# A change to a kernel

A Trainium2 kernel in Tile for eight cores. Each change is traced through the code before it is run; then its result is given, and at the end why.

## The kernel

This version passes the check below.

~~~python
import numpy as np
import ml_dtypes
import concourse.bass as bass
from concourse import mybir
from concourse.libnrt import PhysicalAddress, physical_to_logical_core_id
from concourse.replica_groups import get_dma_mask_from_physical
BF = mybir.dt.bfloat16
F32 = mybir.dt.float32
ALU = mybir.AluOpType
ACTF = mybir.ActivationFunctionType
AX = mybir.AxisListType
ET = mybir.EngineType
EPS = 1e-5
S = 32
CH = ((0, 128), (128, 128), (256, 96))
def input_shard_spec():
    return {}
def _tables():
    c = np.zeros((128, 512), np.float32)
    p = np.arange(128)
    c[:, 0:512] = np.repeat(np.arange(32) - 32, 16)[None, :]
    hit = (p[:, None] % 64) == (p[None, :] // 2)
    d = np.zeros((8, 128, 520), np.float32)
    d[:, :, 264:392] = 0.5 * hit
    d[:, :, 392:520] = np.where(p[None, :] % 2 == 0, 1.0, -1.0) * hit
    inv = 1.0 / 10000.0 ** (np.arange(0, 128, 2) / 128.0)
    for r in range(8):
        th = 2.0 * (p * 8 + r)[:, None] * inv[None, :]
        d[r, :, 0:64] = 0.5 * np.cos(th)
        d[r, :, 64:128] = -0.5 * np.cos(th)
        d[r, :, 128:192] = -0.5 * np.sin(th)
        d[r, :, 192:256] = -0.5 * np.sin(th)
        d[r, :, 256:264] = np.arange(8)[None, :] < r
    bf = ml_dtypes.bfloat16
    return c.astype(bf), d.astype(bf)
def _rank(arm):
    return arm.logical % 8
def _phys(arm):
    first = int(arm) % 128 - int(arm) % 8
    return {physical_to_logical_core_id(q, arm.node_id_4) % 8: q for q in range(first, first + 8)}
def kernel(tc, ins, outs):
    nc = tc.nc
    V, G, A, T, SP = nc.vector, nc.gpsimd, nc.scalar, nc.tensor, nc.sync
    out = outs[0]
    ctab, dtab = _tables()
    ctab_d = nc.inline_tensor(ctab, name="ctab")
    dtab_d = nc.inline_tensor(dtab, name="dtab")
    with tc.sbuf_pool(name="sb", bufs=1) as sb, tc.psum_pool(name="ps", bufs=1) as ps:
        def st(shape, name, dt=BF):
            return sb.tile(shape, dt, name=name)
        def pt(name, shape, tag, bufs, dt=F32):
            return ps.tile(shape, dt, name=name, tag=tag, bufs=bufs)
        x = [st([128, 256], "x%d" % k) for k in range(2)]
        ident = st([128, 128], "ident")
        ct = st([128, 512], "ct")
        gw = st([16, 256], "gw")
        gbq = st([128, 6], "gbq")
        brow = st([128, 768], "brow")
        win = st([128, 2, 768], "win")
        dtt = st([128, 520], "dtt")
        swg = st([128, 2, 352], "swg")
        swu = st([128, 2, 352], "swu")
        wg = st([128, 2, 2, 176], "wg")
        wu = st([128, 2, 2, 176], "wu")
        wd = st([88, 2, 2, 256], "wd")
        swd = st([128, 3, 256], "swd")
        wout = st([128, 2, 256], "wout")
        xr = [st([128, 8, 2, S], "xr%d" % e) for e in range(2)]
        mall = st([128, 8, 32], "mall")
        aall = st([128, 8, 6], "aall", F32)
        yr = [st([128, 2, 256], "yr%d" % e) for e in range(2)]
        om = [st([128, 256], "om%d" % k) for k in range(2)]
        oall = [st([128, 8, 256], "oall%d" % k) for k in range(2)]
        ustr_t = st([128, 128], "ustr")
        ustr = ustr_t[:]
        iota = ct[:, 0:512].rearrange("p (s e) -> p s e", e=16)
        with tc.manual_schedule(engines={ET.PE, ET.DVE, ET.Activation, ET.Pool, ET.SP}):
            ones_t = st([128, 128], "ones")
            ones = ones_t[:]
            V.memset(ones, 1.0)
            V.memset(brow[:], 0.0)
            mhalf = st([128, 4], "mhalf", F32)
            V.memset(mhalf[:], -0.5)
            xv = ins["L0_attn_X"].rearrange("k (p r) d -> r k p d", r=8)
            A.preload_act_table(ACTF.Silu)
            G.affine_select(ident[:], ones, [[-1, 128]], ALU.is_equal, 0.0, base=0, channel_multiplier=1)
            G.affine_select(ustr, ones, [[1, 128]], ALU.is_gt, 0.0, base=0, channel_multiplier=-1)
            with nc.allow_non_contiguous_dma("tiny column vectors"):
                G.dma_start(out=gbq[:, 0:2], in_=ins["L0_attn_gamma"].rearrange("(t p) -> p t", p=128))
                G.dma_start(out=gbq[:, 2:4], in_=ins["L0_attn_beta"].rearrange("(t p) -> p t", p=128))
            for arm in tc.SwitchCoreId([ET.SP, ET.Activation], n=128):
                r = _rank(arm)
                SP.dma_start(out=x[0][:], in_=xv[r, 0])
                A.dma_start(out=gw[:], in_=ins["L0_ffn_gate_w"][:, :])
                SP.dma_start(out=x[1][:], in_=xv[r, 1])
                A.dma_start(out=ct[:], in_=ctab_d[:, :])
                SP.dma_start(out=win[:], in_=ins["L0_attn_W_in"].rearrange("(t p) n -> p t n", p=128))
                A.dma_start(out=brow[0:1, 0:512], in_=ins["L0_attn_b_in"][256:768].rearrange("(o n) -> o n", o=1))
                SP.dma_start(out=wg[:], in_=ins["L0_ffn_w_gate"][2 * r:2 * r + 2].rearrange("e (p t) i -> p e t i", t=2))
                SP.dma_start(out=wu[:], in_=ins["L0_ffn_w_up"][2 * r:2 * r + 2].rearrange("e (p t) i -> p e t i", t=2))
                SP.dma_start(out=dtt[:], in_=dtab_d[r, :, :])
                SP.dma_start(out=wd[:], in_=ins["L0_ffn_w_down"][2 * r:2 * r + 2].rearrange("e (m p) n -> p e m n", p=88))
        with tc.manual_schedule(engines={ET.PE, ET.DVE, ET.Activation, ET.Pool, ET.SP}), \
                tc.collective(replica_groups=[list(range(8))], sems=8,
                              shared_outs=[xr[0][:], xr[1][:], mall[:], aall[:], yr[0][:], yr[1][:], oall[0][:], oall[1][:]]) as cc:
            def fill(dst, n, width):
                for _ in range(n):
                    T.matmul(dst[:, 0:width], ones, ones.unsqueeze(1).broadcast_to([128, width // 128, 128]) if width > 128 else ones[:, 0:width],
                             start=True, stop=True)
            wt = pt("warm", [128, 512], "mm", 4)
            fill(wt, 4, 512)
            fill(wt, 1, 128)
            xT = [st([128, 2, 128], "xT%d" % k) for k in range(2)]
            gT = st([128, 2, 16], "gT")
            bst = st([128, 2, 6], "bst", F32)
            mv = st([128, 2, 2], "mv", F32)
            vv = st([128, 2, 2], "vv", F32)
            rr = st([128, 2, 2], "rr", F32)
            lgs = st([128, 2, 16], "lgs", F32)
            m8 = st([128, 2, 8], "m8", F32)
            mask = st([128, 2, 16], "mask")
            xn = [st([128, 256], "xn%d" % k) for k in range(2)]
            xnn = [st([128, 256], "xnn%d" % k) for k in range(2)]
            base = [st([128, 256], "base%d" % k, F32) for k in range(2)]
            th = st([128, 16], "th", F32)
            nb = st([128, 1], "nb", F32)
            ex = st([128, 16], "ex", F32)
            em = st([128, 16], "em", F32)
            E4 = st([128, 1], "E4", F32)
            Z = st([128, 1], "Z", F32)
            den = st([128, 1], "den", F32)
            w = st([128, 16], "w")
            mtmp = st([128, 8, 16], "mtmp")
            mixf = st([128, 2, 128], "mixf", F32)
            def xpose(k):
                tp = pt("xTp", [128, 2, 128], "tr", 2, BF)
                for t in range(2):
                    T.transpose(tp[:, t, :], x[k][:, t * 128:(t + 1) * 128], ident[:])
                A.copy(xT[k][:], tp[:])
            def mean_var(k):
                V.bn_aggr(mv[:, k, :], bst[:, k, :])
            def var_eps(k):
                V.tensor_scalar(vv[:, k, 0:1], mv[:, k, 1:2], EPS, None, ALU.add)
                V.tensor_scalar(vv[:, k, 1:2], mv[:, k, 1:2], 1.0 + EPS, EPS * EPS, ALU.mult, ALU.add)
            V.bn_stats(bst[:, 0, :], x[0][:])
            xpose(0)
            gps = pt("gps", [128, 2, 16], "tr", 2, BF)
            for t in range(2):
                T.transpose(gps[:, t, :], gw[:, t * 128:(t + 1) * 128], ident[0:16, 0:16])
            mean_var(0)
            V.tensor_scalar(gT[:], gps[:], -0.5, None, ALU.mult)
            var_eps(0)
            for i in range(2):
                G.tensor_tensor(rr[:, 0, i:i + 1], vv[:, 0, i:i + 1], mhalf[:, 0:1], ALU.pow)
            lg = [pt("lg0", [128, 512], "sm", 2), None]
            def logits_mm(k, dst):
                for t in range(2):
                    T.matmul(dst, xT[k][:, t, :], gT[:, t, :], start=(t == 0), stop=(t == 1))
            fill(lg[0], 1, 256)
            for t in range(2):
                T.matmul(lg[0][:, 16:32], ones, gT[:, t, :], start=(t == 0), stop=(t == 1))
            logits_mm(0, lg[0][:, 0:16])
            xpose(1)
            sgs = st([128, 16], "sgs", F32)
            V.bn_stats(bst[:, 1, :], x[1][:])
            V.tensor_copy(sgs[:], lg[0][:, 16:32])
            mean_var(1)
            V.scalar_tensor_tensor(lgs[:, 0], sgs[:], mv[:, 0, 0:1], lg[0][:, 0:16], ALU.mult, ALU.subtract)
            V.tensor_scalar(vv[:, 1, 0:1], mv[:, 1, 1:2], EPS, None, ALU.add)
            V.max(m8[:, 0, :], lgs[:, 0, :])
            V.tensor_scalar(vv[:, 1, 1:2], mv[:, 1, 1:2], 1.0 + EPS, EPS * EPS, ALU.mult, ALU.add)
            V.tensor_tensor(mask[:, 0], lgs[:, 0], m8[:, 0, 3:4].broadcast_to([128, 16]), ALU.is_ge)
            G.tensor_tensor(rr[:, 1, :], vv[:, 1, :], mhalf[:, 0:2], ALU.pow)
            rk = pt("rk", [128, 512], "sm", 2)
            fill(rk, 3, 256)
            T.matmul(rk[:, 0:16], ustr, mask[:, 0, :], start=True, stop=True)
            lg[1] = pt("lg1", [128, 16], "sm", 2)
            logits_mm(1, lg[1][:])
            V.tensor_scalar(xn[0][:], x[0][:], mv[:, 0, 0:1], rr[:, 0, 0:1], ALU.subtract, ALU.mult)
            lrm = st([128, 16], "lrm")
            V.scalar_tensor_tensor(lrm[:], mask[:, 0], -float(S), rk[:, 0:16], ALU.mult, ALU.add)
            V.scalar_tensor_tensor(lgs[:, 1], sgs[:], mv[:, 1, 0:1], lg[1][:], ALU.mult, ALU.subtract)
            oh = st([128, S, 16], "oh")
            V.tensor_tensor(oh[:], lrm[:].unsqueeze(1).broadcast_to([128, S, 16]), iota, ALU.is_equal)
            V.tensor_scalar(xnn[0][:], x[0][:], mv[:, 0, 0:1], rr[:, 0, 1:2], ALU.subtract, ALU.mult)
            G.tensor_tensor(base[0][:], x[0][:], xn[0][:], ALU.add)
            V.tensor_scalar(xnn[1][:], x[1][:], mv[:, 1, 0:1], rr[:, 1, 1:2], ALU.subtract, ALU.mult)
            gbf = st([128, 6], "gbf", F32)
            V.tensor_copy(gbf[:, 0:4], gbq[:, 0:4])
            V.scalar_tensor_tensor(nb[:], m8[:, 0, 0:1], -1.0, rr[:, 0, 0:1], ALU.mult, ALU.mult)
            xs = [st([128, 8, 2, S], "xs%d" % e) for e in range(2)]
            for e in range(2):
                gp = [pt("gp%d%d" % (e, t), [128, 8, S], "mm", 4) for t in range(2)]
                if e == 0:
                    fill(gp[0][:].rearrange("p r s -> p (r s)"), 4, 256)
                for t in range(2):
                    T.matmul(gp[t][:], xn[0][:, t::2], oh[:, :, e::2].rearrange("p s r -> p r s"), start=True, stop=True)
                A.copy(xs[e][:, :, 0, :], gp[0][:])
                V.tensor_copy(xs[e][:, :, 1, :], gp[1][:])
                if e == 0:
                    V.memset(swg[0:1, 0, 0:1], 0.0)
                    SP.dma_start(out=swg[:], in_=ins["L0_ffn_sw_gate"].rearrange("(t p) n -> p t n", p=128))
                    SP.dma_start(out=swu[:], in_=ins["L0_ffn_sw_up"].rearrange("(t p) n -> p t n", p=128))
                    SP.dma_start(out=wout[:], in_=ins["L0_attn_W_out"].rearrange("(t p) n -> p t n", p=128))
                    SP.dma_start(out=swd[:, 0:2], in_=ins["L0_ffn_sw_down"][0:256].rearrange("(m p) n -> p m n", p=128))
                    SP.dma_start(out=swd[0:96, 2], in_=ins["L0_ffn_sw_down"][256:352])
                    SP.dma_start(out=brow[0:1, 512:768], in_=ins["L0_attn_b_out"].rearrange("(o n) -> o n", o=1))
                inc = cc.remote_dma_broadcast_einops(
                    xr[e][:].rearrange("p r t s -> p (r t s)"), xs[e][:].rearrange("p r t s -> p (r t s)"),
                    remote_sem=cc.sems[e], rearrange="R p (S f) -> S p (R f)")
                cc.wait_inc(cc.sems[e], inc, acquire=[xr[e][:]])
            xnT = st([128, 2, 2, 128], "xnT")
            xaT = st([128, 2, 2, 128], "xaT")
            xap = []
            for k in range(2):
                tp = pt("xap%d" % k, [128, 2, 128], "tr", 2, BF)
                xap.append(tp)
                for t in range(2):
                    T.transpose(tp[:, t], xnn[k][:, t * 128:(t + 1) * 128], ident[:])
            for t in range(2):
                A.activation(xaT[:, t, 0], xap[0][:, t], ACTF.Identity, scale=gbf[:, t:t + 1], bias=gbf[:, 2 + t:3 + t])
                V.tensor_scalar(xaT[:, t, 1], xap[1][:, t], gbf[:, t:t + 1], gbf[:, 2 + t:3 + t], ALU.mult, ALU.add)
            V.max(m8[:, 1, :], lgs[:, 1, :])
            V.tensor_scalar(xn[1][:], x[1][:], mv[:, 1, 0:1], rr[:, 1, 0:1], ALU.subtract, ALU.mult)
            V.tensor_tensor(mask[:, 1], lgs[:, 1], m8[:, 1, 3:4].broadcast_to([128, 16]), ALU.is_ge)
            inc = cc.remote_dma_broadcast_einops(
                mall[:].rearrange("p r f -> p (r f)"), mask[:].rearrange("p k e -> p (k e)"),
                remote_sem=cc.sems[2], repeat="R p f -> S p (R f)")
            cc.wait_inc(cc.sems[2], inc, acquire=[mall[:]])
            A.activation(th[:], lgs[:, 0], ACTF.Tanh, scale=rr[:, 0, 0:1], bias=nb[:, 0:1])
            def xnT_k(k):
                tp = pt("xnp", [128, 2, 128], "tr", 2, BF)
                for t in range(2):
                    T.transpose(tp[:, t], xn[k][:, t * 128:(t + 1) * 128], ident[:])
                V.tensor_copy(xnT[:, :, k], tp[:])
            kv = [st([128, 2, 2, 128], "kv%d" % k) for k in range(2)]
            ss = st([128, 2, 2], "ss", F32)
            sqj = st([128, 2, 2, 128], "sqj")
            Dt = [st([128, 3, 128], "Dt%d" % k) for k in range(2)]
            Gt = [st([128, 2, 128], "Gt%d" % k) for k in range(2)]
            ssq = st([128, 2], "ssq", F32)
            sden = st([128, 2], "sden")
            def rotcols(ap):
                return ap.rearrange("p (v h f j) -> p v h j f", v=2, h=2, j=2)[:, :, 0]
            def passcols(ap):
                return ap.rearrange("p (v h d) -> p v h d", v=2, h=2)[:, :, 1]
            def keyval_mm(k):
                kp = pt("kp%d" % k, [128, 2, 2, 128], "mm", 4)
                for h, sel in ((0, passcols), (1, rotcols)):
                    T.matmul(kp[:, h], ones, sel(brow[:, 0:512]), start=True, stop=False)
                    for t in range(2):
                        T.matmul(kp[:, h], xaT[:, t, k], sel(win[:, t, 256:768]), start=False, stop=(t == 1))
                return kp
            def square(k, v, kp):
                if v == 0:
                    A.activation(sqj[:, 0], kp[:, :, v, :], ACTF.Square, accum_out=ss[:, k, v:v + 1])
                else:
                    V.scalar_tensor_tensor(sqj[:, 1], kv[k][:, :, v, :], 1.0, kv[k][:, :, v, :], ALU.mult, ALU.mult, accum_out=ss[:, k, v:v + 1])
            def prods(k, E):
                E.tensor_tensor(Dt[k][:, 0:2], kv[k][:, :, 0], kv[k][:, :, 1], ALU.mult)
                for j in range(2):
                    E.tensor_tensor(Dt[k][:, 2, j * 64:(j + 1) * 64], kv[k][:, 1, 0, j * 64:(j + 1) * 64],
                                    kv[k][:, 1, 1, (1 - j) * 64:(2 - j) * 64], ALU.mult)
                E.tensor_tensor(Gt[k][:], Dt[k][:, 1:3], dtt[:, 0:256].rearrange("p (a b) -> p a b", a=2), ALU.mult)
            def norms(k):
                V.tensor_tensor(ssq[:, k:k + 1], ss[:, k, 0:1], ss[:, k, 1:2], ALU.mult)
                G.tensor_tensor(sden[:, k:k + 1], ssq[:, k:k + 1], mhalf[:, 0:1], ALU.pow)
            mid = [st([88, 2, 256], "mid%d" % e) for e in range(2)]
            sge = [st([88, 2, 256], "sge%d" % e) for e in range(2)]
            ys = [st([128, 2, 256], "ys%d" % e) for e in range(2)]
            def expert_up(e):
                pg = pt("epg%d" % e, [88, 2, 256], "mm", 4)
                pu = pt("epu%d" % e, [88, 2, 256], "mm", 4)
                for dst, w_ in ((pg, wg), (pu, wu)):
                    for m in range(2):
                        for t in range(2):
                            T.matmul(dst[:, m], w_[:, e, t, m * 88:(m + 1) * 88], xr[e][:, :, t, :].rearrange("p r (g s) -> p g r s", g=2),
                                     start=(t == 0), stop=(t == 1))
                return pg, pu
            def expert_act(e, pgu):
                A.activation(sge[e][:], pgu[0][:], ACTF.Silu)
                V.tensor_tensor(mid[e][:], sge[e][:], pgu[1][:], ALU.mult)
            def expert_down(e):
                yp = [pt("yp%d%d" % (e, g), [128, 256], "mm", 4) for g in range(2)]
                for g in range(2):
                    for m in range(2):
                        T.matmul(yp[g][:], mid[e][:, m, g * 128:(g + 1) * 128], wd[:, e, m, :], start=(m == 0), stop=(m == 1))
                A.copy(ys[e][:, 0], yp[0][:])
                V.tensor_copy(ys[e][:, 1], yp[1][:])
                inc = cc.remote_dma_broadcast_einops(
                    yr[e][:].rearrange("p g d -> p (g d)"), ys[e][:].rearrange("p g d -> p (g d)"),
                    remote_sem=cc.sems[3 + e], rearrange="R (S s) f -> S (s R) f")
                cc.wait_inc(cc.sems[3 + e], inc, acquire=[yr[e][:]])
            mids = st([128, 3, 256], "mids")
            sgs_ = st([128, 3, 256], "sgsh")
            def shared(c, tag="mm", bufs=4):
                c0, cn = CH[c]
                pgs = [pt("pgu%d%d" % (c, i), [128, 256], tag, bufs) for i in range(2)]
                for i, wt_ in ((0, swg), (1, swu)):
                    for t in range(2):
                        T.matmul(pgs[i][0:cn], wt_[:, t, c0:c0 + cn], xnT[:, t].rearrange("p k n -> p (k n)"), start=(t == 0), stop=(t == 1))
                A.activation(sgs_[0:cn, c], pgs[0][0:cn], ACTF.Silu)
                return pgs[1]
            def shared_mul(c, pu):
                cn = CH[c][1]
                V.tensor_tensor(mids[0:cn, c], sgs_[0:cn, c], pu[0:cn], ALU.mult)
            with nc.allow_non_contiguous_dma("tiny column vectors"):
                G.dma_start(out=gbq[:, 4:6], in_=ins["L0_attn_b_in"][0:256].rearrange("(t p) -> p t", p=128))
            G.tensor_tensor(base[1][:], x[1][:], xn[1][:], ALU.add)
            kp0 = keyval_mm(0)
            kp1 = keyval_mm(1)
            V.tensor_scalar(ex[:], th[:], -1.0, 1.0, ALU.mult, ALU.add)
            A.copy(kv[0][:], kp0[:])
            prods(0, G)
            square(0, 0, kp0)
            V.reciprocal(ex[:], ex[:])
            square(0, 1, kp0)
            xnT_k(0)
            V.scalar_tensor_tensor(ex[:], th[:], 1.0, ex[:], ALU.add, ALU.mult)
            xnT_k(1)
            e0 = expert_up(0)
            A.copy(kv[1][:], kp1[:])
            V.tensor_tensor(ssq[:, 0:1], ss[:, 0, 0:1], ss[:, 0, 1:2], ALU.mult)
            G.tensor_tensor(sden[:, 0:1], ssq[:, 0:1], mhalf[:, 0:1], ALU.pow)
            V.tensor_tensor(em[:], ex[:], mask[:, 0], ALU.mult)
            V.reduce_sum(Z[:], ex[:], axis=AX.X)
            A.activation(sge[0][:], e0[0][:], ACTF.Silu)
            square(1, 1, kp1)
            V.reduce_sum(E4[:], em[:], axis=AX.X)
            square(1, 0, kp1)
            e1 = expert_up(1)
            V.tensor_tensor(Dt[1][:, 0:2], kv[1][:, :, 0], kv[1][:, :, 1], ALU.mult)
            V.scalar_tensor_tensor(den[:], Z[:], 1e-20, E4[:], ALU.mult, ALU.add)
            for j in range(2):
                V.tensor_tensor(Dt[1][:, 2, j * 64:(j + 1) * 64], kv[1][:, 1, 0, j * 64:(j + 1) * 64],
                                kv[1][:, 1, 1, (1 - j) * 64:(2 - j) * 64], ALU.mult)
            V.tensor_tensor(ssq[:, 1:2], ss[:, 1, 0:1], ss[:, 1, 1:2], ALU.mult)
            G.tensor_tensor(sden[:, 1:2], ssq[:, 1:2], mhalf[:, 0:1], ALU.pow)
            V.reciprocal(den[:], den[:])
            V.tensor_tensor(Gt[1][:], Dt[1][:, 1:3], dtt[:, 0:256].rearrange("p (a b) -> p a b", a=2), ALU.mult)
            A.activation(sge[1][:], e1[0][:], ACTF.Silu)
            V.tensor_tensor(mid[0][:], sge[0][:], e0[1][:], ALU.mult)
            s0 = shared(0, "tr", 2)
            V.tensor_scalar(em[:], em[:], den[:, 0:1], None, ALU.mult)
            V.tensor_tensor(mid[1][:], sge[1][:], e1[1][:], ALU.mult)
            G.tensor_tensor(mtmp[:], mall[:, :, 0:16], dtt[:, 256:264].unsqueeze(2).broadcast_to([128, 8, 16]), ALU.mult)
            G.tensor_copy(mixf[:], dtt[:, 264:520].rearrange("p (a b) -> p a b", a=2))
            aps = pt("aps", [128, 3, 2], "sm", 2)
            gr = pt("gr", [128, 16], "sm", 2)
            for q in range(8):
                T.matmul(gr[:], ustr, mall[:, q, 0:16], start=(q == 0), stop=False)
            for k in range(2):
                s1 = sden[:, k:k + 1]
                T.matmul(aps[:, 0, k:k + 1], Dt[k][:, 1], s1, start=True, stop=True)
                T.matmul(aps[:, 1, k:k + 1], Gt[k][:, 0], s1, start=True, stop=False)
                T.matmul(aps[:, 1, k:k + 1], Gt[k][:, 1], s1, start=False, stop=True)
                T.matmul(aps[:, 2, k:k + 1], Dt[k][:, 0], s1, start=True, stop=True)
            apart = st([128, 6], "apart", F32)
            V.tensor_copy(apart[:], aps[:].rearrange("p t k -> p (t k)"))
            inc = cc.remote_dma_broadcast_einops(
                aall[:].rearrange("p r f -> p (r f)"), apart[:], remote_sem=cc.sems[5], repeat="R p f -> S p (R f)")
            cc.wait_inc(cc.sems[5], inc, acquire=[aall[:]])
            shared_mul(0, s0)
            expert_down(0)
            for q in range(8):
                T.matmul(gr[:], ident[:], mtmp[:, q, :], start=False, stop=(q == 7))
            s1_ = shared(1, "tr", 2)
            V.scalar_tensor_tensor(w[:], gr[:], 128.0, em[:], ALU.is_lt, ALU.mult)
            expert_down(1)
            shared_mul(1, s1_)
            s2 = shared(2)
            ohw = st([128, S * 16], "ohw")
            V.tensor_tensor(ohw[:].rearrange("p (s e) -> p s e", e=16), oh[:], w[:].unsqueeze(1).broadcast_to([128, S, 16]), ALU.mult)
            asum = st([128, 6], "asum", F32)
            V.reduce_sum(asum[:], aall[:].rearrange("p r f -> p f r"), axis=AX.X)
            V.tensor_copy(gbf[:, 4:6], gbq[:, 4:6])
            shared_mul(2, s2)
            qp = [pt("qp%d" % t2, [128, 256], "mm", 4) for t2 in range(2)]
            for t2 in (1, 0):
                for t in range(2):
                    T.matmul(qp[t2][:], win[:, t, t2 * 128:(t2 + 1) * 128], xaT[:, t].rearrange("p k n -> p (k n)"), start=(t == 0), stop=(t == 1))
            apx = pt("apx", [128, 2], "sm", 2)
            T.matmul(apx[:], mixf[:, 0], asum[:, 0:2], start=True, stop=False)
            T.matmul(apx[:], mixf[:, 1], asum[:, 2:4], start=False, stop=True)
            asc = st([128, 2, 2], "asc", F32)
            bqa = st([128, 2], "bqa", F32)
            V.tensor_scalar(asc[:, 1], asum[:, 4:6], 0.5, 0.5, ALU.mult, ALU.add)
            V.tensor_scalar(asc[:, 0], apx[:], 0.5, 0.5, ALU.mult, ALU.add)
            V.tensor_scalar(bqa[:], asc[:, 1], gbf[:, 5:6], None, ALU.mult)
            qa = [st([128, 2, 128], "qa%d" % k) for k in range(2)]
            fin = [None, None]
            for k in (1, 0):
                cols = slice(k * 128, (k + 1) * 128)
                A.activation(qa[k][:, 1], qp[1][:, cols], ACTF.Identity, scale=asc[:, 1, k:k + 1], bias=bqa[:, k:k + 1])
                V.tensor_scalar(qa[k][:, 0], qp[0][:, cols], gbf[:, 4:5], asc[:, 0, k:k + 1], ALU.add, ALU.mult)
            ohT = st([128, 2, 2, 128], "ohT")
            for k in (1, 0):
                cols = slice(k * 128, (k + 1) * 128)
                fin[k] = pt("fin%d" % k, [128, 256], "mm", 4)
                T.matmul(fin[k][:], ones, brow[:, 512:768], start=True, stop=False)
                for c, (c0, cn) in enumerate(CH):
                    T.matmul(fin[k][:], mids[0:cn, c, cols], swd[0:cn, c, :], start=False, stop=False)
                for t in range(2):
                    T.matmul(fin[k][:], qa[k][:, t], wout[:, t, :], start=False, stop=(k == 1 and t == 1))
                if k == 1:
                    V.tensor_tensor(om[1][:], fin[1][:], base[1][:], ALU.add)
                    tp3 = pt("tp3", [128, 2, 2, 128], "tr", 2, BF)
                    for e in range(2):
                        for g in range(2):
                            T.transpose(tp3[:, e, g, :], ohw[:, g * 256 + e:(g + 1) * 256:2], ident[:])
                    A.copy(ohT[:], tp3[:])
            for e in range(2):
                for g in range(2):
                    T.matmul(fin[0][:], ohT[:, e, g, :], yr[e][:, g, :], start=False, stop=(e == 1 and g == 1))
            V.tensor_tensor(om[0][:], fin[0][:], base[0][:], ALU.add)
            for arm in tc.SwitchCoreId([ET.Pool, ET.SP], n=128):
                r, phys = _rank(arm), _phys(arm)
                to = PhysicalAddress.from_phys(phys[0], node_id=arm.node_id_4)
                for k in (1, 0):
                    cc.remote_dma(oall[k][:, r, :], om[k][:], remote_sem=cc.sems[6 + k], pid=to.pnc, routing_id=to.rid,
                                  dma_engine_mask=get_dma_mask_from_physical(int(arm) % 128, phys[0]))
                if r == 0:
                    inc = sum(bin(get_dma_mask_from_physical(q, phys[0])).count("1") for q in phys.values())
                    for k in (1, 0):
                        cc.wait_inc(cc.sems[6 + k], inc, acquire=[oall[k][:]])
                        SP.dma_start(out=out[k].rearrange("(p r) d -> p r d", r=8), in_=oall[k][:])
~~~

## The check

Each version is built for the chip and then run in the instruction-level simulator with its race detector on. The run must end, and the outputs must be finite and agree with the reference within bounds. A version can fail by a data race, a semaphore race, a deadlock, NaN or inf, wrong values, a read of memory that it has not written, or a refusal by the build. The simulator fills memory that was never written with NaN and refuses most reads of bytes that still belong to an earlier tile. Tile gives a tile its slot at its first write; tiles of one tag take their slots in the order in which the code first writes them, while other ready work may be reordered; a deadlock over slots is found when the kernel is built. The race detector takes semaphore waits and drains, with what follows from them, as order. Queue order serves between TensorE's matmuls and transposes, except in the row-tile case below; on another engine it does not order a compute instruction's write after an earlier compute instruction's read, whatever the distance. It also counts as data races, when nothing orders them, two engines on one PSUM bank and 32-partition quadrant, reads included; two matmuls from different row tiles of one tiling mode into one bank and quadrant; and two Pool instructions in which different Q7 cores both read or both write the same 16 partitions, the cores being counted from each operand's start partition. A wait on an engine's compute instruction covers its earlier compute instructions. Most reads of SBUF or PSUM bytes last written under another tensor's name are refused, padding included.

## Change 1, to the kernel above

~~~diff
--- before.py
+++ after.py
@@ -12,6 +12,7 @@
 ET = mybir.EngineType
 EPS = 1e-5
 S = 32
+CAP = 128
 CH = ((0, 128), (128, 128), (256, 96))
 def input_shard_spec():
     return {}
@@ -346,9 +347,11 @@
             G.tensor_tensor(mtmp[:], mall[:, :, 0:16], dtt[:, 256:264].unsqueeze(2).broadcast_to([128, 8, 16]), ALU.mult)
             G.tensor_copy(mixf[:], dtt[:, 264:520].rearrange("p (a b) -> p a b", a=2))
             aps = pt("aps", [128, 3, 2], "sm", 2)
-            gr = pt("gr", [128, 16], "sm", 2)
+            gr = pt("gr", [128, 2, 16], "sm", 2)
             for q in range(8):
-                T.matmul(gr[:], ustr, mall[:, q, 0:16], start=(q == 0), stop=False)
+                T.matmul(gr[:, 1], ones, mall[:, q, 0:16], start=(q == 0), stop=(q == 7))
+            for q in range(8):
+                T.matmul(gr[:, 0], ustr, mall[:, q, 0:16], start=(q == 0), stop=False)
             for k in range(2):
                 s1 = sden[:, k:k + 1]
                 T.matmul(aps[:, 0, k:k + 1], Dt[k][:, 1], s1, start=True, stop=True)
@@ -363,9 +366,20 @@
             shared_mul(0, s0)
             expert_down(0)
             for q in range(8):
-                T.matmul(gr[:], ident[:], mtmp[:, q, :], start=False, stop=(q == 7))
+                T.matmul(gr[:, 0], ident[:], mtmp[:, q, :], start=False, stop=(q == 7))
             s1_ = shared(1, "tr", 2)
-            V.scalar_tensor_tensor(w[:], gr[:], 128.0, em[:], ALU.is_lt, ALU.mult)
+            V.scalar_tensor_tensor(w[:], gr[:, 0], float(CAP), em[:], ALU.is_lt, ALU.mult)
+            wres = st([128, 2, 16], "wres", F32)
+            left = st([128, 16], "left", F32)
+            nleft = st([128, 1], "nleft", F32)
+            V.scalar_tensor_tensor(wres[:, 0], lrm[:], 0.0, w[:], ALU.is_ge, ALU.mult)
+            V.scalar_tensor_tensor(left[:], gr[:, 1], float(CAP), wres[:, 0], ALU.is_lt, ALU.add, accum_out=nleft[:])
+            nlb = st([128, 1], "nlb")
+            V.tensor_scalar(nlb[:], nleft[:], 0.0, None, ALU.is_gt)
+            nlp = pt("nlp", [128, 1], "sm", 2)
+            T.matmul(nlp[:], ones, nlb[:], start=True, stop=True)
+            flag = st([1, 1], "flag", mybir.dt.int32)
+            V.tensor_copy(flag[:], nlp[0:1, :])
             expert_down(1)
             shared_mul(1, s1_)
             s2 = shared(2)
@@ -403,12 +417,57 @@
                 for t in range(2):
                     T.matmul(fin[k][:], qa[k][:, t], wout[:, t, :], start=False, stop=(k == 1 and t == 1))
                 if k == 1:
-                    V.tensor_tensor(om[1][:], fin[1][:], base[1][:], ALU.add)
                     tp3 = pt("tp3", [128, 2, 2, 128], "tr", 2, BF)
                     for e in range(2):
                         for g in range(2):
                             T.transpose(tp3[:, e, g, :], ohw[:, g * 256 + e:(g + 1) * 256:2], ident[:])
                     A.copy(ohT[:], tp3[:])
+            rest = nc.values_load(flag[0:1, 0:1], engines=(ET.PE, ET.DVE, ET.Activation, ET.SP), min_val=0, max_val=128)
+            with tc.If(rest > 0):
+                V.scalar_tensor_tensor(nb[:], m8[:, 1, 0:1], -1.0, rr[:, 1, 0:1], ALU.mult, ALU.mult)
+                A.activation(th[:], lgs[:, 1], ACTF.Tanh, scale=rr[:, 1, 0:1], bias=nb[:, 0:1])
+                V.tensor_scalar(ex[:], th[:], -1.0, 1.0, ALU.mult, ALU.add)
+                V.reciprocal(ex[:], ex[:])
+                V.scalar_tensor_tensor(ex[:], th[:], 1.0, ex[:], ALU.add, ALU.mult)
+                V.tensor_tensor(em[:], ex[:], mask[:, 1], ALU.mult)
+                V.reduce_sum(Z[:], ex[:], axis=AX.X)
+                V.reduce_sum(E4[:], em[:], axis=AX.X)
+                V.scalar_tensor_tensor(den[:], Z[:], 1e-20, E4[:], ALU.mult, ALU.add)
+                V.reciprocal(den[:], den[:])
+                V.tensor_scalar(em[:], em[:], den[:, 0:1], None, ALU.mult)
+                V.tensor_tensor(mtmp[:], mall[:, :, 16:32], dtt[:, 256:264].unsqueeze(2).broadcast_to([128, 8, 16]), ALU.mult)
+                gr1 = pt("gr1", [128, 16], "sm", 2)
+                for q in range(8):
+                    T.matmul(gr1[:], ustr, mall[:, q, 16:32], start=(q == 0), stop=False)
+                for q in range(8):
+                    T.matmul(gr1[:], ones, mall[:, q, 0:16], start=False, stop=False)
+                for q in range(8):
+                    T.matmul(gr1[:], ident[:], mtmp[:, q, :], start=False, stop=(q == 7))
+                V.scalar_tensor_tensor(wres[:, 1], gr1[:], float(CAP), em[:], ALU.is_lt, ALU.mult)
+                fwg = st([128, 2, 176], "fwg")
+                fwu = st([128, 2, 176], "fwu")
+                fwd = st([88, 2, 256], "fwd")
+                fsg = st([88, 256], "fsg")
+                fmid = st([88, 2, 256], "fmid")
+                fpg = pt("fpg", [88, 256], "mm", 4)
+                fpu = pt("fpu", [88, 256], "mm", 4)
+                fys = [pt("fy%d" % k, [128, 256], "tr", 2) for k in range(2)]
+                for e in range(16):
+                    SP.dma_start(out=fwg[:], in_=ins["L0_ffn_w_gate"][e].rearrange("(t p) i -> p t i", p=128))
+                    SP.dma_start(out=fwu[:], in_=ins["L0_ffn_w_up"][e].rearrange("(t p) i -> p t i", p=128))
+                    SP.dma_start(out=fwd[:], in_=ins["L0_ffn_w_down"][e].rearrange("(m p) n -> p m n", p=88))
+                    for m in range(2):
+                        for dst, w_ in ((fpg, fwg), (fpu, fwu)):
+                            for t in range(2):
+                                T.matmul(dst[:], w_[:, t, m * 88:(m + 1) * 88], xnT[:, t].rearrange("p k n -> p (k n)"), start=(t == 0), stop=(t == 1))
+                        A.activation(fsg[:], fpg[:], ACTF.Silu)
+                        V.tensor_tensor(fmid[:, m], fsg[:], fpu[:], ALU.mult)
+                    for k in range(2):
+                        fy = fys[k]
+                        for m in range(2):
+                            T.matmul(fy[:], fmid[:, m, k * 128:(k + 1) * 128], fwd[:, m, :], start=(m == 0), stop=(m == 1))
+                        V.scalar_tensor_tensor(base[k][:], fy[:], wres[:, k, e:e + 1], base[k][:], ALU.mult, ALU.add)
+            V.tensor_tensor(om[1][:], fin[1][:], base[1][:], ALU.add)
             for e in range(2):
                 for g in range(2):
                     T.matmul(fin[0][:], ohT[:, e, g, :], yr[e][:, g, :], start=False, stop=(e == 1 and g == 1))
~~~

### Trace

1. The hunks in order.
 - Hunk 1 adds `CAP = 128`, a Python constant.
 - Hunk 2 reshapes `gr` to `[128, 2, 16]` (tag "sm", 2 slots, 128 bytes of one bank) and adds eight `ones` matmuls into `gr[:, 1]` ahead of the `ustr` group in `gr[:, 0]`.
 - Hunk 3 retargets the `ident` matmuls and the read for `w` to `gr[:, 0]`. It adds SBUF tiles `wres`, `left`, `nleft`, `nlb`, `flag` and one "sm" tile `nlp`.
 - Hunk 4 moves the `om[1]` add later, adds `nc.values_load` of `flag` on four engines, and adds a `tc.If` holding a second-batch routing and a loop over 16 experts. New PSUM tiles are `gr1` ("sm"), `fpg` and `fpu` ("mm"), `fy0` and `fy1` ("tr"). New SBUF tiles are `fwg`, `fwu`, `fwd`, `fsg`, `fmid`. No collective semaphore changes.

2. The constant. `float(CAP)` is 128.0, the literal it replaces in `w`. Nothing changes there.

3. Bits in the `gr` bank. At q=0 `T.matmul(gr[:, 1], ones, ..., start=True)` clears the bank's bits and writes columns 16..31; q=1..6 add; q=7 ends. Then `gr[:, 0]` with start=True clears the bits again. Does that harm `gr[:, 1]`? The Trainium skill's PSUM page says that only bits are cleared, not data, and no further matmul goes to columns 16..31. The first group is finished, so its counts stand. The `ident` matmuls later use start=False onto columns 0..15, whose bits the `ustr` group set. Between them `aps` uses starts, but `aps` is a separate live tile in the other "sm" bank. `expert_down(0)` writes "mm" banks. The sum in `gr[:, 0]` is the one the old code formed.

4. Slots of "sm". First writes run `lg0`, `rk`, `lg1`, `gr`, `aps`, `nlp`, `apx`, then `gr1`; `gr` precedes `aps` because its matmul comes first. With two slots: `lg0` 0, `rk` 1, `lg1` 0, `gr` 1, `aps` 0. `nlp` needs one of `gr` or `aps` to be free. The last read of `aps` is the copy into `apart`; the last read of `gr` is `left`. Both stand earlier on VectorE than the write of `nlb`, which the `nlp` matmul needs anyway. `apx` takes the other slot, also free. `gr1` needs `nlp` gone, and `V.tensor_copy(flag[:], nlp[0:1, :])` comes much earlier. Could the in-order queues close a cycle? TensorE reaches `nlp` after the `ident` matmuls and `shared(1)`; VectorE reaches `nlb` after `w`, `wres`, `left`, none of which waits on anything behind `nlp`. `expert_down(1)` is behind `nlp` on TensorE, and its VectorE copy is behind the `flag` copy. No cycle.

5. Operands of hunk 3. `wres[:, 0] = (lrm >= 0) * w`: all in SBUF, `lrm` written before `oh`, `w` a few lines above. `left = (gr[:, 1] < 128) + wres[:, 0]` has one PSUM input and one SBUF input, inside the page's limit of one PSUM tensor input on VectorE. `accum_out` is float32. Does it sum, given op1 is add here and mult elsewhere? `square` uses op1 mult with an accumulator that must be a sum of squares for the norms, so it sums; with add any reading is a sum as well. `nlb` is exactly 0 or 1, so `nlp` is an integer 0..128 on every partition and fits `min_val=0, max_val=128`. `flag` is int32, a dtype-converting copy from float32 PSUM into SBUF. Legal.

6. Which way does the branch go? Batch 0 makes 1024 x 4 = 4096 selections over 16 experts, 256 on average, so every total being at least 128 is likely and `gr[:, 1] < 128` is false. A selected token with `lrm >= 0` already has 32 local predecessors, at a global position near 256, so its `w` is normally 0. The earlier version computes no routed output for batch 1 and none beyond slot 32 yet agrees with the reference, which fits a flag of 0. If the flag were positive, the body must be right, so it is traced next.

7. Routing in the body. `nb`, `th`, `ex`, `em`, `Z`, `E4`, `den` are rewritten by the batch-0 recipe with index 1. Sources `m8[:, 1]`, `lgs[:, 1]`, `rr[:, 1]`, `mask[:, 1]` were all written before. Their batch-0 last readers are earlier and on tracked tiles. `gr1` sums `ustr` on columns 16:32, `ones` on 0:16 (all of batch 0), and `ident` on the lower-rank mask: the global position of a batch-1 token. One start, one stop, one group. `mtmp` is now written by VectorE after TensorE's old reads; Tile orders that write after them.

8. Expert loop. e=0: `fwg` is `[128, 2, 176]` from `(t p)`, so row t*128+p meets `xnT[:, t]`, built from `xn[k][:, t * 128:(t + 1) * 128]`. The layout differs from `wg`'s `(p t)`, but that one pairs with `t::2`. Is this mismatch an error? No, each pair is consistent. The matmul has K=128, M=88, N=256 float32, 1 KiB of one bank. m=1 reuses `fpg` after the Silu read it. `fy` contracts 88 rows twice, N=256. `base[k]` gains `fy * wres[:, k, e]`, one PSUM input. e=7 and e=15 repeat the same single buffers, with Tile's waits between the DMA and the last matmul. `wres[:, 1]` is written in the body before its only readers.

9. Slots of "mm" and "tr" at the branch. "mm" holds `fin1` and `fin0`, both live across it; `qp1` and `qp0` have had their last reads in the `qa` lines. `fpg` and `fpu` take those two. That is 4 of 4. Does holding `fin1` longer, because `om[1]` moved, starve anything? Nothing else asks for "mm" afterwards. "tr" holds `tp3`, released by `A.copy(ohT[:], tp3[:])`; `s0` and `s1_` went earlier. `fy0` and `fy1` fit. In total 4+2+2 = 8 banks, as before. SBUF grows by about 4 KiB on a small footprint.

10. Branch not taken. Which later lines read bytes that only the body writes? After it come `om[1]` (`fin[1]`, `base[1]`), the `fin[0]` matmuls (`ohT`, `yr`), and `om[0]`. `base` was written by Pool before. None depends on a body-only tile.

11. Engines of the branch. The body issues on TensorE, VectorE, ScalarE and SP, exactly the four in `engines=`. Pool has nothing in it; `mtmp` there uses `V`. The `fin[0]` group is open across the branch: it resumes with start=False in its own bank, and the body's starts hit other banks. The ordering of `flag` against four register loads, and of waits placed inside a branch that is skipped, falls to Tile, which makes all semaphores. Whether the builder accepts `tc.If` inside this manual schedule and collective is not shown by the printed lines.

12. Cross-core effects. The flag may differ by core, but the body has no remote DMA and no `cc` wait, so a core taking it is only later. The final `remote_dma` sends and counts are unchanged, and `om[1]` is written before its send in code order.

13. Weighing. No fault has been found. The riskiest new access is the `flag` register load that steers four engines; its writer is the `V.tensor_copy(flag[:], nlp[0:1, :])`, placed well before. Remaining doubt is the unprinted handling of a conditional inside the collective, where a build refusal or a missing order would show first. The forecast is a pass.

Verdict before the run: it passes the check (chance of passing: 72 in 100).

### Result

The version passed the check.

## Why change 1 passed

A near version deadlocked:

~~~text
concourse.bass_interp.DeadlockException: Deadlock detected!
Tile fpg_1854 (needed by I-1807, BassTileConditionalBlock from kernel.py::426) is waiting for a slot of tag 'mm' of pool 'ps' (bufs=4); only 2 of that tag's slots are held (by fin0_1787, fin1_1774), but this control-flow block can't start until as many are free as its body uses.
If the tiles on a line above must be live at the same time, raise bufs= for their tag or give some of them another tag.
Core 0, ins I-2283, InstTensorTensor from kernel.py::469 deadlocked waiting for instruction I-2282, InstTensorScalarPtr from kernel.py::468 to complete in instruction I-2283
[cut]
~~~

From that version to this one:

~~~diff
--- before.py
+++ after.py
@@ -450,4 +450,7 @@
                 fsg = st([88, 256], "fsg")
                 fmid = st([88, 2, 256], "fmid")
+                fpg = pt("fpg", [88, 256], "mm", 4)
+                fpu = pt("fpu", [88, 256], "mm", 4)
+                fys = [pt("fy%d" % k, [128, 256], "tr", 2) for k in range(2)]
                 for e in range(16):
                     SP.dma_start(out=fwg[:], in_=ins["L0_ffn_w_gate"][e].rearrange("(t p) i -> p t i", p=128))
@@ -455,6 +458,4 @@
                     SP.dma_start(out=fwd[:], in_=ins["L0_ffn_w_down"][e].rearrange("(m p) n -> p m n", p=88))
                     for m in range(2):
-                        fpg = pt("fpg", [88, 256], "mm", 4)
-                        fpu = pt("fpu", [88, 256], "mm", 4)
                         for dst, w_ in ((fpg, fwg), (fpu, fwu)):
                             for t in range(2):
@@ -463,5 +464,5 @@
                         V.tensor_tensor(fmid[:, m], fsg[:], fpu[:], ALU.mult)
                     for k in range(2):
-                        fy = pt("fy", [128, 256], "tr", 2)
+                        fy = fys[k]
                         for m in range(2):
                             T.matmul(fy[:], fmid[:, m, k * 128:(k + 1) * 128], fwd[:, m, :], start=(m == 0), stop=(m == 1))
~~~

The place most easily broken is PSUM slots at the conditional. The near version's message states the rule: "this control-flow block can't start until as many are free as its body uses". The block is charged for the slots its body uses, and it is scheduled as a unit.

At the branch `fin1` and `fin0` hold two of the four "mm" slots. `fin0` cannot be released first, because its last matmuls and the `om[0]` add come after the block.

The near version called `pt("fpg", ...)` and `pt("fpu", ...)` inside `for m in range(2)`, itself inside `for e in range(16)`: 64 tiles of "mm". The message names `fpg_1854` as waiting although only two slots are held. Two free slots therefore did not satisfy the block, so its need was above two; its only "mm" tiles were these repeated ones. It also called `pt("fy", ...)` per `k`, 32 tiles of "tr".

Here `fpg = pt("fpg", [88, 256], "mm", 4)` and `fpu = pt("fpu", [88, 256], "mm", 4)` stand before the loop, so the body uses two "mm" tiles, which fit beside the two `fin` tiles. `fys` gives two "tr" tiles once `tp3` is released by `A.copy(ohT[:], tp3[:])`, and `gr1` needs one "sm" slot.

On a chip. No chip run of this version is shown, and a pass in the simulator leaves that open.

The trace in hindsight. The forecast was right. Step 9 decided it: two `fin` tiles plus `fpg` and `fpu` make 4 of 4, and `fys` fills "tr". It counted the body's tiles correctly but did not state that the block needs all its slots before it starts; the message supplies that.

Step 10 is true but incomplete in "`base` was written by Pool before. None depends on a body-only tile": the body's VectorE line `V.scalar_tensor_tensor(base[k][:], ...)` also writes `base`, and both `om` adds read it. The branch-not-taken conclusion stands.

Step 6 rested on an estimate of the inputs, and step 11 on unseen builder handling. The pass settles that the conditional is accepted; it does not show which way the flag went.

To carry over. When a conditional is added to a Tile kernel with PSUM tiles live across it, count, for each tag that has such a tile, the tiles that its body first writes, loops included, against the slots still free at its start. Creating reused tiles once before the loop keeps that count small.
